# Tail schedule: output stores delayed by one unit on the sync engine, and the second normalisation moved ahead of the finishing sum on the vector engine

A Trainium2 kernel in raw Bass, reviewed for correctness before it was run.

## The reference

~~~python
import numpy as np
import jax
import jax.numpy as jnp
def _softmax(x, axis=-1):
    return jax.nn.softmax(x, axis=axis)
def _gelu(x):
    return jax.nn.gelu(x, approximate=True)
def _silu(x):
    return jax.nn.silu(x)
def _sigmoid(x):
    return jax.nn.sigmoid(x)
def _layernorm(x, axis=-1, eps=1e-05):
    m = jnp.mean(x, axis=axis, keepdims=True)
    v = jnp.var(x, axis=axis, keepdims=True)
    return (x - m) / jnp.sqrt(v + eps)
def _scatter_add(tgt, idx, src, axis=0):
    return tgt.at[idx].add(src)
def _segment_sum(src, seg, n):
    return jax.ops.segment_sum(src, seg, n)
kernel_name = 'mk_seq_preln_d1_jaxref_r8_4fbdae'
def setup_inputs(seed: int=0):
    np.random.seed(seed)
    _w = jnp.asarray
    def _L0_attn_setup():
        import jax, jax.numpy as jnp
        import numpy as np
        DIM = 128
        NHEAD = 16
        HEAD_DIM = DIM // NHEAD
        def _rotate_half(t):
            h = t.shape[-1] // 2
            return jnp.concatenate([-t[..., h:], t[..., :h]], axis=-1)
        key = jax.random.key(seed)
        ks = jax.random.split(key, 5)
        B, N = (4, 256)
        return {'x': jax.random.normal(ks[0], (B, N, DIM), dtype=jnp.float32), 'qkv_w': jax.random.normal(ks[1], (3 * DIM, DIM), dtype=jnp.float32) * 0.02, 'qkv_b': jax.random.normal(ks[2], (3 * DIM,), dtype=jnp.float32) * 0.02, 'proj_w': jax.random.normal(ks[3], (DIM, DIM), dtype=jnp.float32) * 0.02, 'proj_b': jax.random.normal(ks[4], (DIM,), dtype=jnp.float32) * 0.02}
    _L0_attn_in = _L0_attn_setup()
    def _L0_ffn_setup():
        import jax, jax.numpy as jnp
        import numpy as np
        B, S, H, E = (2, 1024, 128, 8)
        SCALE = 0.5
        key = jax.random.key(seed)
        k1, k2 = jax.random.split(key)
        x = jax.random.normal(k1, (B, S, H), dtype=jnp.float32)
        gate_w = jax.random.normal(k2, (E, H), dtype=jnp.float32) * 0.02
        coeff = SCALE * (1.0 + 0.05 * jnp.arange(E, dtype=jnp.float32))
        expert_w = coeff[:, None, None] * jnp.eye(H, dtype=jnp.float32)
        return {'x': x, 'gate_w': gate_w, 'expert_w': expert_w}
    _L0_ffn_in = _L0_ffn_setup()
    _d = {'L0_attn_x': _L0_attn_in['x'], 'L0_attn_qkv_w': _L0_attn_in['qkv_w'], 'L0_attn_qkv_b': _L0_attn_in['qkv_b'], 'L0_attn_proj_w': _L0_attn_in['proj_w'], 'L0_attn_proj_b': _L0_attn_in['proj_b'], 'L0_ffn_gate_w': _L0_ffn_in['gate_w'], 'L0_ffn_expert_w': _L0_ffn_in['expert_w']}
    _x0 = _d['L0_attn_x']
    _d['L0_attn_x'] = jax.random.normal(jax.random.fold_in(jax.random.key(seed), 1), (4, 1024, 128), dtype=_x0.dtype)
    del _x0
    return _d
def reference(L0_attn_x, L0_attn_qkv_w, L0_attn_qkv_b, L0_attn_proj_w, L0_attn_proj_b, L0_ffn_gate_w, L0_ffn_expert_w):
    def _L0_attn_ref(x, qkv_w, qkv_b, proj_w, proj_b):
        import jax, jax.numpy as jnp
        import numpy as np
        DIM = 128
        NHEAD = 16
        HEAD_DIM = DIM // NHEAD
        def _rotate_half(t):
            h = t.shape[-1] // 2
            return jnp.concatenate([-t[..., h:], t[..., :h]], axis=-1)
        B, N, D = x.shape
        H, hd = (NHEAD, HEAD_DIM)
        qkv = x @ qkv_w.T + qkv_b
        qkv = jnp.transpose(qkv.reshape(B, N, 3, H, hd), (2, 0, 3, 1, 4))
        q, k, v = (qkv[0], qkv[1], qkv[2])
        inv_freq = 1.0 / 10000.0 ** (jnp.arange(0, hd, 2, dtype=x.dtype) / hd)
        pos = jnp.arange(N, dtype=x.dtype)
        freqs = pos[:, None] * inv_freq[None, :]
        emb = jnp.concatenate([freqs, freqs], axis=-1)
        cos = jnp.cos(emb)[None, None, None]
        sin = jnp.sin(emb)[None, None, None]
        q = q * cos + _rotate_half(q) * sin
        k = k * cos + _rotate_half(k) * sin
        scale = hd ** (-0.5)
        attn = jnp.einsum('abhqd,abhkd->abhqk', q, k) * scale
        attn = jax.nn.softmax(attn, axis=-1)
        out = jnp.einsum('abhqk,bhkd->abhqd', attn, v)
        out = jnp.swapaxes(out, 1, 2).reshape(B, N, D)
        out = out @ proj_w.T + proj_b
        return out
    def _L0_ffn_ref(x, gate_w, expert_w):
        import jax, jax.numpy as jnp
        import numpy as np
        B, S, H, E = (2, 1024, 128, 8)
        SCALE = 0.5
        scores = jnp.einsum('bsh,eh->bse', x, gate_w)
        chosen = jnp.argmax(scores, axis=-1)
        onehot = jax.nn.one_hot(chosen, gate_w.shape[0], dtype=x.dtype)
        expert_out = jnp.einsum('bsh,efh->bsef', x, expert_w)
        return x + jnp.einsum('bsef,bse->bsf', expert_out, onehot)
    x = L0_attn_x
    x = x + _L0_attn_ref(_layernorm(x, axis=-1), L0_attn_qkv_w, L0_attn_qkv_b, L0_attn_proj_w, L0_attn_proj_b)
    x = x + _L0_ffn_ref(_layernorm(x, axis=-1), L0_ffn_gate_w, L0_ffn_expert_w)
    return x
_drawn_inputs = setup_inputs
def setup_inputs(seed=0):
    import zlib
    import numpy as np
    out = dict(_drawn_inputs(seed))
    spreads = {}
    factors = {'L0_attn_qkv_w': 8.0, 'L0_attn_qkv_b': 8.0, 'L0_attn_proj_w': 8.0, 'L0_attn_proj_b': 2.721}
    for name, (base, spread) in spreads.items():
        noise = np.random.default_rng([zlib.crc32(name.encode()), seed]).standard_normal(out[name].shape)
        drawn = base * np.exp(spread * noise) if base else spread * noise
        out[name] = jnp.asarray(drawn.astype(out[name].dtype))
    for name, factor in factors.items():
        out[name] = (out[name] * factor).astype(out[name].dtype)
    return out
~~~

## The kernel before

This version passed the check below.

Parts that the change does not touch are left out, as marked.

~~~python
import concourse.bass as bass
from concourse import mybir
from contextlib import ExitStack
P = 128
B, N, D = 4, 1024, 128
H, HD = 16, 8
E = 8
TILES = B * N // P
TPB = N // P
HALF = 512
UT = HALF // P
HEADS = B * H
SCALE = float(HD) ** -0.5
EPS = 1e-5
OR = HD + 1
CG = 32
Q_PARTS = [0, 1, 2, 0, 1, 0]
K_PARTS = [0, 0, 0, 1, 1, 2]
SPLITS = 3
PAIR = 2
SROWS = len(Q_PARTS) * PAIR * HD
BLOCK_AT = [K_PARTS.index(s) * PAIR * HD for s in range(SPLITS)]
GROUPS_C = P // HD
HALF_R = HALF // GROUPS_C
BLOCK = N // GROUPS_C
QH = 4
QUADS = HEADS // QH
STEPS = 32
LAG_S = 12
LUMP = 2
S_OFF = STEPS + LAG_S
V_OFF = S_OFF + LUMP + 1
T_DEN = V_OFF + STEPS + 8
T_PROJ, T_ROOT, T_GATES = 12, 15, 20
T_MAX = STEPS + 3
SLOTS = 8
EV = E // 2
def layer_kernel(nc, x, qkv_w, qkv_b, proj_w, proj_b, gate_w, expert_w, ident_rot_c, cos_c, sin_c, rank_c, mine_c, out, parts, max_rows, heads_t, rden_t):
    f32, bf16 = mybir.dt.float32, mybir.dt.bfloat16
    ALU, ACT, AX = mybir.AluOpType, mybir.ActivationFunctionType, mybir.AxisListType
    ctx = ExitStack()
    with ctx:
        def sb(name, shape, dt=f32):
            return ctx.enter_context(nc.sbuf_tensor(name, shape, dt))
        def pb(name, shape, dt=f32):
            return ctx.enter_context(nc.psum_tensor(name, shape, dt))
        def sem(name):
            return ctx.enter_context(nc.semaphore(name))
# ... lines 49 to 111 left out
        rstdt = sb("rstdt", [P, 2, UT])
        y_all = prob[:, 0:4, :, :].rearrange("p s a (b d) -> p (s a b) d", d=D)
        sel = prob[:, 4:6, :, :].rearrange("p s a (b d) -> p s (a b) d", d=D)
        sel2 = prob[:, 6:8, :, :].rearrange("p g a (b c d) -> p g (a b) c d", c=2, d=D)
# ... lines 116 to 139 left out
        t_at = [sem("attn_staged_even"), sem("attn_staged_odd")]
        t_an, t_y_ps = sem("attn_normalised"), sem("proj_in_psum")
        t_x1, t_bn, t_mv, t_std, t_rstd, t_z = sem("x1_made"), sem("t_bn_stats"), sem("t_mean_var"), sem("t_std"), sem("t_rstd"), sem("z_made")
        t_zt_ps, t_zt_sb, t_g_ps = sem("z_t_in_psum"), sem("z_t_in_sbuf"), sem("gate_in_psum")
        t_hit, t_best, t_rnk, t_brnk, t_oh = sem("best_hit"), sem("best_score"), sem("ranked"), sem("best_rank"), sem("onehot_made")
        t_x1z, t_e_ps, t_selV, t_selA = sem("x1_plus_z"), sem("experts_in_psum"), sem("selected_by_vector"), sem("selected_by_scalar")
        t_s4, t_s2, t_s1, t_out = sem("summed_to_4"), sem("summed_to_2"), sem("summed_to_1"), sem("out_made")
        s_ost = [sem("quad_stored_even"), sem("quad_stored_odd")]
        s_out = sem("out_stored")
        out_t = out.rearrange("b (t p) d -> p (b t) d", p=P)
        block = ctx.enter_context(nc.Block())
        def at(t, off, base, it):
            q, u = divmod(t - off, STEPS)
            if isinstance(base, int) and not 0 <= base + q < QUADS:
                return None, 0, 0, 0
            return base + q, q % 2, it + q // 2, u
        def turns(eng, turn, peel=1, between=()):
            turn(0, 0, 0, 2 * peel * STEPS)
# ... lines 158 to 165 left out
        def sums_at(rows, g):
            return rows.rearrange("c (j n) -> c j n", j=H)[:, bass.ds((g % (H // QH)) * QH, QH), bass.ds((g // (H // QH)) * BLOCK, BLOCK)]
        def need(eng, semaphore, count):
            if not isinstance(count, int) or count > 0:
                eng.wait_ge(semaphore, count)
        UNITS = TILES // UT
        LOADS = SPLITS * 2
        STATS = [(0, TPB), (TPB, TILES)]
        def units(eng, unit, peel=0):
            for n in range(2 * peel):
                unit(n, n % 2, 2)
            with eng.Fori(peel, UNITS // 2 - 1) as it:
                for g in range(2):
                    unit(it * 2 + g, g, 2)
            unit(UNITS - 2, 0, 1)
            unit(UNITS - 1, 1, 0)
        @block.sync
        def _(sp):
# ... lines 184 to 197 left out
            def park(f):
                for s in range(SPLITS):
                    for qk in range(2):
# ... lines 201 to 204 left out
                        else:
                            sp.wait_ge(s_lo, f * 2 + qk + 1)
                        sp.dma_start(parts[qk, s, :, bass.ds(f * HALF, HALF)], split_sb[:, qk, s, :]).then_inc(s_parts[qk], 16)
            def parked(units_done):
                for qk in range(2):
                    sp.wait_ge(s_parts[qk], 16 * SPLITS * (units_done + 1))
            def load_stack(qk, g, to, signal):
                cols = bass.ds((g // (H // QH)) * N, N)
                for s in range(SPLITS):
                    meets = SPLITS - s
                    for pair in range(2):
                        feats = bass.ds(((g % (H // QH)) * 2 + pair) * PAIR * HD, PAIR * HD)
                        src = parts[1, s:s + 1, feats, cols].broadcast_to((meets, PAIR * HD, N)) if qk else parts[0, 0:meets, feats, cols]
                        sp.dma_start(to[BLOCK_AT[s]:BLOCK_AT[s] + meets * PAIR * HD, pair, :], src).then_inc(signal, 16)
            def store_quad(g, par):
                tok = [((g % (H // QH)) * QH + j) * (N // QH) + (g // (H // QH)) * BLOCK for j in range(QH)]
                sp.wait_ge(s_o, g * 2 + 2)
                for j in range(QH):
                    sp.dma_start(heads_t[:, :, bass.ds(tok[j], BLOCK)].rearrange("c o r -> o c r"),
                                 o_sb[j * CG:j * CG + OR, par, :, :].rearrange("o h (c r) -> o (h c) r", r=BLOCK)).then_inc(s_ost[par], 16)
            def load_sums(g, par, k):
                sums = sums_at(heads_t[:, HD, :], g)
                sp.wait_ge(s_ost[par], 16 * QH * (k + 1))
                sp.dma_start(den[:, par, :], sums).then_inc(s_den, 16)
            def store_inverted(g, par):
                sp.dma_start(sums_at(rden_t, g), rden[:, par, :]).then_inc(s_rdst, 16)
            def feed(g, par, k, last=False):
                later = not isinstance(g, int) or g > 1
                if not last:
                    if isinstance(g, int) and g == 0:
                        sp.wait_ge(s_qpad, 1)
                        load_stack(0, g + 1, q_in, s_qin)
                        load_stack(1, g + 1, k_mx[:, 1 - par, :, :], s_kmx[1 - par])
                    else:
                        sp.wait_ge(s_qpad, g + 1)
                        load_stack(0, g + 1, q_in, s_qin)
                        sp.wait_ge(s_nat, g * STEPS * 2)
                        sp.wait_ge(s_kpad, g)
                        load_stack(1, g + 1, k_mx[:, 1 - par, :, :], s_kmx[1 - par])
                need(sp, s_sc, (g - 1) * STEPS)
                load_stack(0, g, q_sc[:, par, :, :], s_qsc[par])
                if later:
                    store_quad(g - 2, par)
                    load_sums(g - 2, par, k - 1)
                    sp.wait_ge(s_rd, g - 1)
                sp.wait_ge(s_mt_sb, g + 1)
                sp.dma_start(max_rows[par], ms_t[:, par, :]).then_inc(s_mdram, 16)
                sp.wait_ge(s_mdram, 16 * (g + 1))
                sp.dma_start(q_sc[SROWS:SROWS + PAIR * SPLITS, par, :, :].rearrange("r a n -> r (a n)"), max_rows[par].rearrange("(r c) q -> r (c q)", r=PAIR * SPLITS)).then_inc(s_mrow, 16)
                if later:
                    store_inverted(g - 2, par)
            for f in range(2):
                park(f)
            parked(2)
            sp.wait_ge(s_zeros, 1)
            load_stack(0, 0, q_in, s_qin)
            load_stack(1, 0, k_mx[:, 0, :, :], s_kmx[0])
            with sp.Fori(2, UNITS) as f:
                park(f)
            parked(UNITS)
            for g in range(2):
                feed(g, g, 0)
            with sp.Fori(1, QUADS // 2 - 1) as it:
                for g in range(2):
                    feed(it * 2 + g, g, it)
            for g in range(QUADS - 2, QUADS):
                feed(g, g % 2, QUADS // 2 - 1, g == QUADS - 1)
            def stage(n, g):
                tok = bass.ds(n * HALF, HALF)
                sp.dma_start(a_raw[:, g, :], heads_t[:, 0:HD, tok]).then_inc(t_at[g], 16)
                sp.dma_start(a_rden[:, g, :], rden_t[:, tok].rearrange("c (a n) -> c a n", a=1).broadcast_to((GROUPS_C, HD, HALF))).then_inc(t_at[g], 16)
            sp.wait_ge(s_rdst, 16 * (QUADS - 2))
            for n in range(2):
                stage(n, n)
            store_quad(QUADS - 2, 0)
            load_sums(QUADS - 2, 0, QUADS // 2 - 1)
            sp.wait_ge(s_rd, QUADS - 1)
            store_inverted(QUADS - 2, 0)
            for n in range(2, 4):
                sp.wait_ge(t_an, n - 1)
                stage(n, n % 2)
            store_quad(QUADS - 1, 1)
            load_sums(QUADS - 1, 1, QUADS // 2 - 1)
            def store(n, g, ahead):
                if isinstance(n, int) and n == 1:
                    sp.wait_ge(s_rd, QUADS)
                    store_inverted(QUADS - 1, 1)
                    sp.wait_ge(s_rdst, 16 * QUADS)
                if ahead == 2 and not (isinstance(n, int) and n < 2):
                    sp.wait_ge(t_an, n + 1)
                    stage(n + 2, g)
                sp.wait_ge(t_out, n + 1)
                sp.dma_start(out_t[:, bass.ds(n * UT, UT), :], y_all[:, bass.ds(n * UT, UT), :]).then_inc(s_out, 16)
            units(sp, store, 1)
            sp.wait_ge(s_out, 16 * UNITS)
        @block.gpsimd
        def _(pool):
            nc.gpsimd.memset(eps_c[:, :], EPS).then_inc(s_eps, 1)
            for qk in range(2):
                nc.gpsimd.memset(credit[:, qk:qk + 1], 0.0).then_inc(s_parts[qk], 16 * SPLITS)
            nc.gpsimd.memset(credit[:, 4:5], 0.0).then_inc(s_res, 2)
            nc.gpsimd.memset(zeros[:, :, :, :], 0.0)
            nc.gpsimd.memset(v_ring[:, :, :, :, :], 1.0)
            pool.wait_ge(s_wqkv, 48)
            nc.gpsimd.tensor_copy(ident_bf[:, :], ident).then_inc(s_idbf, 1)
            def residues(f, g, ahead):
                for qk in range(2):
                    pool.wait_ge(s_hi, f * 2 + qk + 1)
                    nc.gpsimd.tensor_tensor(res1[:, qk, :], rope[:, qk, :], split_sb[:, qk, 0, :], ALU.subtract).then_inc(s_res, 1)
                for qk in range(2):
                    pool.wait_ge(s_mid, f * 2 + qk + 1)
                    nc.gpsimd.tensor_tensor(split_sb[:, qk, 2, :], res1[:, qk, :], split_sb[:, qk, 1, :], ALU.subtract).then_inc(s_lo, 1)
            units(pool, residues)
            pool.wait_ge(s_v_sb, UNITS + 1)
            pool.wait_ge(s_rows, 48)
            pool.wait_ge(s_xn, UNITS)
            def values(g, p):
                need(pool, s_pv, (g - 1) * (STEPS // LUMP))
                nc.gpsimd.tensor_copy(v_ring[:, p, :, :, 0:HD], v_all[:, bass.ds((g // (H // QH)) * TPB, TPB), bass.ds((g % (H // QH)) * QH * HD, QH * HD)]
                                      .rearrange("p t (j d) -> p t j d", d=HD)).then_inc(s_vr, 1)
            def split_max(g, p):
                pool.wait_ge(s_neg, g + 1)
                need(pool, s_mt_ps, g - 1)
                high, middle, low = [msp[:, p, :, s, :, :] for s in range(SPLITS)]
                nc.gpsimd.tensor_tensor(high, mneg[:, p, :, :, :], zeros[:, :, :, :], ALU.subtract).then_inc(s_mh, 1)
                pool.wait_ge(s_mh, g + 1)
                nc.gpsimd.tensor_tensor(mres[:, p, :, :, :], mneg[:, p, :, :, :], high, ALU.subtract).then_inc(s_mr, 1)
                pool.wait_ge(s_mr, g + 1)
                nc.gpsimd.tensor_tensor(middle, mres[:, p, :, :, :], zeros[:, :, :, :], ALU.subtract).then_inc(s_mm, 1)
                pool.wait_ge(s_mm, g + 1)
                nc.gpsimd.tensor_tensor(low, mres[:, p, :, :, :], middle, ALU.subtract).then_inc(s_msp, 1)
            def only_mine(to, stack):
                for j in range(PAIR):
                    ins = nc.gpsimd.tensor_tensor(to[:, :, j, :], stack, mine[:, j:j + 1].rearrange("p (a b) -> p a b", a=1).broadcast_to((P, 2, N)), ALU.mult)
                return ins
            def quad(g, p, k, last=False):
                pool.wait_ge(s_kmx[p], 16 * LOADS * (k + 1))
                need(pool, s_sc, (g - 1) * STEPS)
                only_mine(k_sc[:, p, :, :, :], k_mx[:, p, :, :]).then_inc(s_kpad, 1)
                if not last:
                    pool.wait_ge(s_qin, 16 * LOADS * (g + 2))
                    need(pool, s_nat, g * STEPS * 2)
                    only_mine(q_mx[:, 1 - p, :, :, :], q_in[:, :, :]).then_inc(s_qpad, 1)
                values(g, p)
                split_max(g, p)
            nc.gpsimd.tensor_tensor(x_sb[:, :, :], x_sb[:, :, :], pb_row[:, :].rearrange("p (a d) -> p a d", a=1).broadcast_to((P, TILES, D)), ALU.add).then_inc(s_xb, 1)
            for p in range(2):
                quad(p, p, 0)
            with pool.Fori(1, QUADS // 2 - 1) as it:
                for p in range(2):
                    quad(it * 2 + p, p, it)
            for p in range(2):
                quad(QUADS - 2 + p, p, QUADS // 2 - 1, p == 1)
            def normalise(n, g):
                pool.wait_ge(t_at[g], 32 * ((n - g) // 2 + 1))
                nc.gpsimd.tensor_tensor(a_t[:, g, :], a_raw[:, g, :], a_rden[:, g, :], ALU.mult).then_inc(t_an, 1)
            def combine(n, g, ahead):
                need(pool, t_out, n - 1)
                for t in range(UT):
                    c = n * UT + t + 1
# ... lines 365 to 368 left out
                    nc.gpsimd.tensor_tensor(sel2[:, g, t, :, :], sel[:, t % 2, 0:2, :], sel[:, t % 2, 2:4, :], ALU.add).then_inc(t_s2, 1)
                    if t == 1 and ahead == 2:
                        normalise(n + 2, g)
            normalise(0, 0)
            normalise(1, 1)
            units(pool, combine, 1)
        @block.scalar
        def _(act):
# ... lines 377 to 381 left out
            def xt_copy(f, g):
                act.wait_ge(s_xt_ps, f + 1)
                nc.scalar.activation(xn_t[:, g, :], ps_m[:, :], ACT.Copy).then_inc(s_xt_sb, 1)
            def high_middle(f, g, ahead):
                if ahead:
                    xt_copy(f + 1, 1 - g)
                for qk in range(2):
# ... lines 389 to 396 left out
            roots(1)
            units(act, high_middle)
            act.wait_ge(s_tw_ps, 1)
            nc.scalar.activation(ew_t[:, :, :].rearrange("p e d -> p (e d)"), ps_s[0][:, :], ACT.Copy)
            nc.scalar.activation(pw_t[:, :], ps_s[1][:, 0:P], ACT.Copy)
            nc.scalar.activation(gw_t[:, :], ps_s[1][:, P:P + E], ACT.Copy).then_inc(s_tw_sb, 1)
            def turn(base, it, start, end):
                for t in range(start, end):
                    g, par, k, u = at(t, S_OFF, base, it)
                    if g is not None:
                        if u % LUMP == 0:
                            need(act, s_pv, g * (STEPS // LUMP) + u // LUMP - SLOTS // LUMP + 1)
                        act.wait_ge(s_sc, g * STEPS + u + 1)
                        nc.scalar.activation(prob[:, u % SLOTS, :, :].rearrange("p a q -> p (a q)"), ps_s[u % 2][:, :], ACT.Exp, scale=SCALE).then_inc(s_exp, 1)
                    g, par, k, u = at(t, T_MAX, base, it)
                    if g is not None and u == 0:
                        act.wait_ge(s_mt_ps, g + 1)
                        need(act, s_mdram, 16 * (g - 1))
                        nc.scalar.activation(ms_t[:, par, :], ps_mt, ACT.Copy).then_inc(s_mt_sb, 1)
                    g, par, k, u = at(t, V_OFF + 1, base, it)
                    if g is not None and u % (STEPS // 2) == STEPS // 2 - LUMP:
                        half = u // (STEPS // 2)
                        act.wait_ge(s_pv, (g * 2 + half + 1) * (STEPS // 2 // LUMP))
# ... lines 420 to 424 left out
            def z_copy(n, g):
                act.wait_ge(t_zt_ps, n + 1)
                nc.scalar.activation(z_t[:, g, :], ps_m[:, :], ACT.Copy).then_inc(t_zt_sb, 1)
            def select(n, g, t):
                act.wait_ge(t_e_ps, n * UT + t + 1)
                act.wait_ge(t_oh, n + 1)
# ... lines 431 to 433 left out
                ins.then_inc(t_selA, 1)
            def tail_unit(n, g, ahead):
                for t in range(UT - 1):
                    select(n, g, t)
                if ahead:
                    z_copy(n + 1, 1 - g)
                select(n, g, UT - 1)
                if ahead == 2:
                    root(n + 2, g)
            def first_copy():
                z_copy(0, 0)
                root(1, 1)
            turns(act, turn, 1, [(T_ROOT, lambda: root(0, 0)), (T_GATES, first_copy)])
            units(act, tail_unit, 1)
        @block.vector
        def _(dve):
# ... lines 450 to 454 left out
            def statistics(c):
                first, end = STATS[c]
                dve.wait_ge((s_x0, s_x)[c], 16)
                with dve.Fori(first // UT, end // UT) as it:
                    for t in range(UT):
                        nc.vector.bn_stats(bn6[:, bass.ds(it * UT + t, 1), :].rearrange("p a s -> p (a s)"), x_sb[:, bass.ds(it * UT + t, 1), :].rearrange("p a d -> p (a d)")).then_inc(s_bn, 1)
                dve.wait_ge(s_bn, end)
                for t in range(first, end):
# ... lines 463 to 466 left out
            def normalise(f, g):
                for t in range(UT):
                    c = f * UT + t
                    ins = nc.vector.tensor_scalar(xn[:, g, t, :], x_sb[:, bass.ds(c, 1), :].rearrange("p a d -> p (a d)"),
                                                  mv[:, bass.ds(c, 1), 0:1].rearrange("p a s -> p (a s)"), rstd[:, bass.ds(c, 1)], ALU.subtract, ALU.mult)
                ins.then_inc(s_xn, 1)
            def rotate(f, g, ahead):
                if ahead:
                    normalise(f + 1, 1 - g)
                for qk in range(2):
                    n = f * 2 + qk
                    dve.wait_ge(s_qk_ps, n + 1)
                    for a, table in ((0, cos_t), (1, sin_t)):
                        to = rc[:, qk, a, :] if qk else rc[:, qk, a, :].rearrange("p (c r) -> p r c", r=HALF_R)
                        src, tab = ps_s[qk][:, a * HALF:(a + 1) * HALF], table[:, g * HALF:(g + 1) * HALF]
                        if not qk:
                            src, tab = src.rearrange("p (r c) -> p r c", r=HALF_R), tab.rearrange("p (r c) -> p r c", r=HALF_R)
                        ins = nc.vector.scalar_tensor_tensor(to, src, b_qk[:, a, qk:qk + 1], tab, ALU.add, ALU.mult)
                    ins.then_inc(s_rc, 1)
                    dve.wait_ge(s_rc, n + 1 + 2)
                    dve.wait_ge(s_res, n + 1)
                    nc.vector.tensor_tensor(rope[:, qk, :], rc[:, qk, 0, :], rc[:, qk, 1, :], ALU.add).then_inc(s_rope, 1)
                dve.wait_ge(s_v_ps, f + 1)
                nc.vector.tensor_tensor(v_all[:, bass.ds(f * UT, UT), :], ps_o[:, :].rearrange("p (t d) -> p t d", t=UT),
                                        vb_row[:, :].rearrange("p (a d) -> p a d", a=1).broadcast_to((P, UT, D)), ALU.add).then_inc(s_v_sb, 1)
            statistics(0)
            normalise(0, 0)
            dve.wait_ge(s_wt_ps, 1)
            nc.vector.tensor_copy(w_t[:, 0:4, :].rearrange("p c d -> p (c d)"), ps_nat[0][:, :])
            nc.vector.tensor_copy(w_t[:, 4, :], ps_nat[1][:, 0:P])
            nc.vector.tensor_copy(b_qk[:, :, :].rearrange("p a b -> p (a b)"), ps_nat[1][:, P:P + 4]).then_inc(s_wt_sb, 1)
            statistics(1)
            dve.wait_ge(s_const, 48)
            units(dve, rotate)
            dve.wait_ge(s_rows, 48)
            dve.wait_ge(s_qin, 16 * LOADS)
            for j in range(PAIR):
                ins = nc.vector.tensor_scalar(q_mx[:, 0, :, j, :], q_in[:, :, :], mine[:, j:j + 1], None, ALU.mult)
            ins.then_inc(s_qpad, 1)
            def invert(g, par):
                dve.wait_ge(s_den, 16 * (g + 1))
                need(dve, s_rdst, 16 * (g - 1))
                nc.vector.reciprocal(rden[:, par, :], den[:, par, :]).then_inc(s_rd, 1)
            def turn(base, it, start, end):
                for t in range(start, end):
                    g, par, k, u = at(t, 0, base, it)
                    if g is not None:
                        if u == 0:
                            need(dve, s_neg, g - 1)
                        pair, half, tile = u % 2, u // 2 % 2, u // 4
                        for j in range(2):
                            n = u * 2 + j
                            dve.wait_ge(s_nat, g * STEPS * 2 + n + 1)
                            nc.vector.tensor_reduce(mx[:, par, j, pair, tile, half:half + 1], banks_mx[n % 3][:, :], AX.X, ALU.max).then_inc(s_mx, 1)
                        if u == STEPS - 1:
                            dve.wait_ge(s_mx, (g + 1) * STEPS * 2)
                            need(dve, s_msp, g - 1)
                            nc.vector.tensor_reduce(mneg[:, par, :, :, :], mx[:, par, :, :, :, :], AX.X, ALU.max, negate=True).then_inc(s_neg, 1)
                    g, par, k, u = at(t, T_DEN, base, it)
                    if g is not None and u == 0 and not (isinstance(g, int) and g == QUADS - 1):
                        invert(g, par)
            def residual(n, g):
                dve.wait_ge(t_y_ps, n + 1)
                nc.vector.tensor_tensor(x1[:, g, :, :], ps_nat[0][:, :].rearrange("p (t d) -> p t d", t=UT), x_sb[:, bass.ds(n * UT, UT), :], ALU.add).then_inc(t_x1, 1)
                dve.wait_ge(t_x1, n + 1)
                for t in range(UT):
                    nc.vector.bn_stats(bn6t[:, g, t, :], x1[:, g, t, :]).then_inc(t_bn, 1)
                dve.wait_ge(t_bn, n * UT + UT)
                nc.vector.memset(credit[:, 5:6], 0.0)
                for t in range(UT):
                    nc.vector.bn_aggr(mvt[:, g, t, :], bn6t[:, g, t, :]).then_inc(t_mv, 1)
            def second_norm(n, g):
                dve.wait_ge(t_std, n + 1)
                nc.vector.reciprocal(rstdt[:, g, :], stdt[:, g, :]).then_inc(t_rstd, 1)
                dve.wait_ge(t_rstd, n + 1)
                for t in range(UT):
                    ins = nc.vector.tensor_scalar(z[:, g, t, :], x1[:, g, t, :], mvt[:, g, t, 0:1], rstdt[:, g, t:t + 1], ALU.subtract, ALU.mult)
                ins.then_inc(t_z, 1)
                dve.wait_ge(t_z, n + 1)
                nc.vector.tensor_tensor(x1z[:, g, :, :], x1[:, g, :, :], z[:, g, :, :], ALU.add).then_inc(t_x1z, 1)
            def choose(n, g):
                gate = ps_m[:, 0:UT * E].rearrange("p (t e) -> p t e", e=E)
                over = (P, UT, E)
                dve.wait_ge(t_g_ps, n + 1)
                nc.vector.tensor_reduce(best[:, g, :], gate, AX.X, ALU.max).then_inc(t_best, 1)
                dve.wait_ge(t_best, n + 1)
                nc.vector.tensor_tensor(hit[:, g, :, :], gate, best[:, g, :].rearrange("p (t a) -> p t a", a=1).broadcast_to(over), ALU.is_equal).then_inc(t_hit, 1)
                dve.wait_ge(t_hit, n + 1)
                nc.vector.tensor_tensor(rnk[:, g, :, :], hit[:, g, :, :], rank[:, :, :], ALU.mult).then_inc(t_rnk, 1)
                dve.wait_ge(t_rnk, n + 1)
                nc.vector.tensor_reduce(brnk[:, g, :], rnk[:, g, :, :], AX.X, ALU.max).then_inc(t_brnk, 1)
                dve.wait_ge(t_brnk, n + 1)
                nc.vector.tensor_tensor(onehot[:, g, :, :], rnk[:, g, :, :], brnk[:, g, :].rearrange("p (t a) -> p t a", a=1).broadcast_to(over), ALU.is_equal).then_inc(t_oh, 1)
            def select(n, g, t):
                dve.wait_ge(t_e_ps, n * UT + t + 1)
                dve.wait_ge(t_oh, n + 1)
                need(dve, t_s2, n * UT + t - 1)
                nc.vector.tensor_tensor(sel[:, t % 2, 0:EV, :], ps_s[t % 2][:, 0:EV * D].rearrange("p (e d) -> p e d", d=D),
                                        onehot[:, g, t, 0:EV].rearrange("p (e a) -> p e a", a=1).broadcast_to((P, EV, D)), ALU.mult).then_inc(t_selV, 1)
            def finish(n, g):
                dve.wait_ge(t_s2, n * UT + UT)
                nc.vector.tensor_tensor(sel2[:, g, :, 0, :], sel2[:, g, :, 0, :], sel2[:, g, :, 1, :], ALU.add).then_inc(t_s1, 1)
                dve.wait_ge(t_s1, n + 1)
                dve.wait_ge(t_x1z, n + 1)
                nc.vector.tensor_tensor(y_all[:, bass.ds(n * UT, UT), :], sel2[:, g, :, 0, :], x1z[:, g, :, :], ALU.add).then_inc(t_out, 1)
            def tail_unit(n, g, ahead):
                if isinstance(n, int) and n == 1:
                    invert(QUADS - 1, 1)
                select(n, g, 0)
                if not isinstance(n, int) or n > 0:
                    finish(n - 1, 1 - g)
                select(n, g, 1)
                if ahead:
                    second_norm(n + 1, 1 - g)
                select(n, g, 2)
                if ahead == 2:
                    residual(n + 2, g)
                select(n, g, 3)
                if ahead:
                    choose(n + 1, 1 - g)
            def first_unit():
                dve.wait_ge(s_xb, 1)
                residual(0, 0)
                second_norm(0, 0)
                choose(0, 0)
                residual(1, 1)
            turns(dve, turn, 2, [(T_PROJ, first_unit)])
            units(dve, tail_unit, 1)
            finish(UNITS - 1, 1)
        @block.tensor
        def _(pe):
            mm = nc.tensor.matmul
            pe.wait_ge(s_wqkv, 48)
            id_rot = ident_rot[:, :, :].rearrange("p a f -> p (a f)")
            for qk in range(2):
                mm(ps_nat[0][:, qk * 2 * P:(qk + 1) * 2 * P], w_nat[:, qk, :], id_rot, start=True, stop=True)
            mm(ps_nat[1][:, 0:P], w_nat[:, 2, :], ident, start=True, stop=True)
            for a in range(2):
                ins = mm(ps_nat[1][:, P + 2 * a:P + 2 * a + 2], ident_rot[:, a, :], b_cols[:, :], start=True, stop=True)
            ins.then_inc(s_wt_ps, 1)
            def tokens_t(f, g):
                pe.wait_ge(s_xn, f + 1)
                for t in range(UT):
                    ins = nc.tensor.transpose(ps_m[:, t * P:(t + 1) * P], xn[:, g, t, :], ident)
                ins.then_inc(s_xt_ps, 1)
            def project(f, g, ahead):
                pe.wait_ge(s_xt_sb, f + 1)
                for qk in range(2):
                    pe.wait_ge(s_rc, f * 2 + qk + 1)
                    for a in range(2):
                        ins = mm(ps_s[qk][:, a * HALF:(a + 1) * HALF], w_t[:, 2 * qk + a, :], xn_t[:, g, :], start=True, stop=True)
                    ins.then_inc(s_qk_ps, 1)
                    if ahead and qk == 0:
                        tokens_t(f + 1, 1 - g)
                pe.wait_ge(s_v_sb, f + 1)
                for t in range(UT):
                    ins = mm(ps_o[:, t * P:(t + 1) * P], xn_t[:, g, t * P:(t + 1) * P], w_t[:, 4, :], start=True, stop=True)
                ins.then_inc(s_v_ps, 1)
            tokens_t(0, 0)
            pe.wait_ge(s_wt_sb, 1)
            units(pe, project)
            pe.wait_ge(s_rc, 2 * UNITS + 2)
            pe.wait_ge(s_v_sb, UNITS + 1)
            pe.wait_ge(s_idbf, 1)
            pe.wait_ge(s_wtail, 48)
            for e in range(E):
                nc.tensor.transpose(ps_s[0][:, e * P:(e + 1) * P], ew_nat[:, e, :], ident)
            nc.tensor.transpose(ps_s[1][:, 0:P], pw_nat[:, :], ident)
            nc.tensor.transpose(ps_s[1][:, P:P + E], gw_nat[:, :], ident_rot[0:E, 0, 0:E]).then_inc(s_tw_ps, 1)
            MAX_ROWS_AFTER = (T_MAX - STEPS) * 2 - 1
            q_by_c = q_sc[:, :, :, :].rearrange("p g a (u c r) -> p g a c u r", u=2, r=HALF_R)
            def turn(base, it, start, end):
                for t in range(start, end):
                    g, par, k, u = at(t, 0, base, it)
                    if g is not None:
                        pair, half, tile = u % 2, u // 2 % 2, u // 4
                        if u == 0:
                            pe.wait_ge(s_kmx[par], 16 * LOADS * (k + 1))
                            pe.wait_ge(s_qpad, g + 1)
                        for j in range(2):
                            n = u * 2 + j
                            before = n - 3 if n >= 3 else (-1, -3, -2)[n]
                            need(pe, s_mx, g * STEPS * 2 + before + 1)
                            if n == MAX_ROWS_AFTER + 3:
                                need(pe, s_mt_sb, g)
                            mm(banks_mx[n % 3][:, :], q_mx[:, par, pair, j, tile * P:(tile + 1) * P], k_mx[:, par, pair, half * HALF:(half + 1) * HALF],
                               start=True, stop=True).then_inc(s_nat, 1)
                    g, par, k, u = at(t, S_OFF, base, it)
                    if g is not None:
                        pair, tile, half = u % 2, u // 2 % TPB, u // (2 * TPB)
                        if u == 0:
                            pe.wait_ge(s_qsc[par], 16 * LOADS * (k + 1))
                            pe.wait_ge(s_kpad, g + 1)
                            pe.wait_ge(s_mrow, 16 * (g + 1))
                            if isinstance(g, int) and g == 0:
                                pe.wait_ge(s_tw_sb, 1)
                        need(pe, s_exp, g * STEPS + u - 1)
# ... lines 664 to 667 left out
                    g, par, k, u = at(t, V_OFF, base, it)
                    if g is not None and u % LUMP == 0:
                        half = u // (STEPS // 2)
                        if u == 0:
# ... lines 672 to 681 left out
                    g, par, k, u = at(t, T_MAX, base, it)
                    if g is not None and u == 0:
                        pe.wait_ge(s_msp, g + 1)
                        if not (isinstance(g, int) and g == QUADS - 1):
                            pe.wait_ge(s_mx, (g + 1) * STEPS * 2 + MAX_ROWS_AFTER + 1)
                        nc.tensor.transpose(ps_mt, msp[:, par, :, :, :, :].rearrange("p j s a t -> p (j s a t)"), ident_bf[:, :]).then_inc(s_mt_ps, 1)
            def attn_proj(n, g):
                pe.wait_ge(t_an, n + 1)
                need(pe, t_x1, n)
                for t in range(UT):
# ... lines 692 to 704 left out
            def experts(n, g, t):
# ... lines 706 to 710 left out
                ins.then_inc(t_e_ps, 1)
            def tail_unit(n, g, ahead):
                for t in range(UT - 1):
                    experts(n, g, t)
                if ahead:
                    z_transpose(n + 1, 1 - g)
                if ahead == 2:
                    attn_proj(n + 2, g)
                experts(n, g, UT - 1)
                if ahead:
                    gates(n + 1, 1 - g)
            def first_gates():
# ... lines 723 to 725 left out
            turns(pe, turn, 1, [(T_PROJ, lambda: attn_proj(0, 0)), (T_GATES, first_gates)])
            units(pe, tail_unit, 1)
_INS = ["L0_attn_x", "L0_attn_qkv_w", "L0_attn_qkv_b", "L0_attn_proj_w", "L0_attn_proj_b", "L0_ffn_gate_w", "L0_ffn_expert_w"]
def _constants():
# ... lines 730 to 737 left out
    rank = np.tile(np.arange(E, 0, -1, dtype=np.float32), (P, UT, 1))
# ... lines 739 to 741 left out
    mine[r, whose] = 1.0
    return {"ident_rot": id_rot, "cos": np.cos(angle, dtype=np.float32), "sin": np.sin(angle, dtype=np.float32), "rank": rank, "mine": mine}
def kernel(**inputs):
    import numpy as _np
# ... lines 746 to 754 left out
    for name, a in arrays.items():
        args.append(nc.dram_tensor(name, a.shape, _mybir.dt.float32, kind="ExternalInput").ap())
    out = nc.dram_tensor("out_0", (B, N, D), _mybir.dt.float32, kind="ExternalOutput").ap()
    parts = nc.dram_tensor("parts", (2, SPLITS, D, B * N), _mybir.dt.bfloat16).ap()
    max_rows = nc.dram_tensor("max_rows", (2, QH * SPLITS * TPB, P), _mybir.dt.bfloat16).ap()
    heads_t = nc.dram_tensor("heads_t", (GROUPS_C, OR, B * N), _mybir.dt.float32).ap()
    rden_t = nc.dram_tensor("rden_t", (GROUPS_C, B * N), _mybir.dt.float32).ap()
    layer_kernel(nc, *args, out, parts, max_rows, heads_t, rden_t)
    r = _run(nc, [arrays], core_ids=[0])
    return r.results[0]["out_0"]
~~~

## The change

The edit shortens the dependency chain of the tail, where projection, second layernorm and expert selection run unit by unit. On the sync engine, the attention rows for unit n+2 are staged before the store of unit n-1, so that store's wait on `t_out` no longer holds back this load. On the vector engine, `second_norm(n + 1)` moves ahead of `finish(n - 1)`, so the tensor engine gets z earlier. The residual sum x1+z becomes `skip`, kept behind `finish` because both use the same slot of `x1z`.

~~~diff
--- before.py
+++ after.py
@@ -284,19 +284,24 @@
                 sp.wait_ge(t_an, n - 1)
                 stage(n, n % 2)
             store_quad(QUADS - 1, 1)
             load_sums(QUADS - 1, 1, QUADS // 2 - 1)
-            def store(n, g, ahead):
+            def store(n):
+                sp.wait_ge(t_out, n + 1)
+                sp.dma_start(out_t[:, bass.ds(n * UT, UT), :], y_all[:, bass.ds(n * UT, UT), :]).then_inc(s_out, 16)
+            def move(n, g, ahead):
+                if isinstance(n, int) and n == 0:
+                    return
+                if ahead == 2 and not (isinstance(n, int) and n == 1):
+                    sp.wait_ge(t_an, n + 1)
+                    stage(n + 2, g)
+                store(n - 1)
                 if isinstance(n, int) and n == 1:
                     sp.wait_ge(s_rd, QUADS)
                     store_inverted(QUADS - 1, 1)
                     sp.wait_ge(s_rdst, 16 * QUADS)
-                if ahead == 2 and not (isinstance(n, int) and n < 2):
-                    sp.wait_ge(t_an, n + 1)
-                    stage(n + 2, g)
-                sp.wait_ge(t_out, n + 1)
-                sp.dma_start(out_t[:, bass.ds(n * UT, UT), :], y_all[:, bass.ds(n * UT, UT), :]).then_inc(s_out, 16)
-            units(sp, store, 1)
+            units(sp, move, 1)
+            store(UNITS - 1)
             sp.wait_ge(s_out, 16 * UNITS)
         @block.gpsimd
         def _(pool):
             nc.gpsimd.memset(eps_c[:, :], EPS).then_inc(s_eps, 1)
@@ -541,8 +546,9 @@
                 dve.wait_ge(t_rstd, n + 1)
                 for t in range(UT):
                     ins = nc.vector.tensor_scalar(z[:, g, t, :], x1[:, g, t, :], mvt[:, g, t, 0:1], rstdt[:, g, t:t + 1], ALU.subtract, ALU.mult)
                 ins.then_inc(t_z, 1)
+            def skip(n, g):
                 dve.wait_ge(t_z, n + 1)
                 nc.vector.tensor_tensor(x1z[:, g, :, :], x1[:, g, :, :], z[:, g, :, :], ALU.add).then_inc(t_x1z, 1)
             def choose(n, g):
                 gate = ps_m[:, 0:UT * E].rearrange("p (t e) -> p t e", e=E)
@@ -572,13 +578,15 @@
             def tail_unit(n, g, ahead):
                 if isinstance(n, int) and n == 1:
                     invert(QUADS - 1, 1)
                 select(n, g, 0)
+                if ahead:
+                    second_norm(n + 1, 1 - g)
+                select(n, g, 1)
                 if not isinstance(n, int) or n > 0:
                     finish(n - 1, 1 - g)
-                select(n, g, 1)
                 if ahead:
-                    second_norm(n + 1, 1 - g)
+                    skip(n + 1, 1 - g)
                 select(n, g, 2)
                 if ahead == 2:
                     residual(n + 2, g)
                 select(n, g, 3)
@@ -587,8 +595,9 @@
             def first_unit():
                 dve.wait_ge(s_xb, 1)
                 residual(0, 0)
                 second_norm(0, 0)
+                skip(0, 0)
                 choose(0, 0)
                 residual(1, 1)
             turns(dve, turn, 2, [(T_PROJ, first_unit)])
             units(dve, tail_unit, 1)
~~~

## The check

The check is the build for the chip, then a run in the instruction-level simulator with its race detector on. The run must end, and the outputs must be finite and agree with the reference within bounds. The ways it can end:

A. it passes
B. a data race: two accesses to the same memory (SBUF, PSUM or DRAM) that nothing orders, a PSUM bank conflict among them
C. a semaphore race: a wait that different increments can meet, or an increment or clear that is not ordered with a wait and can change what the wait sees
D. deadlock or hang: instructions wait on each other for ever, whether the build finds the cycle, the simulator stops, or the run times out
E. NaN or inf turns up in an output or on the way
F. wrong values: finite, but they differ from the reference by more than the check allows
G. a read of memory that was never written or still holds another tile's data, or an access out of bounds
H. the build refuses the kernel: no space, an operand or instruction that the hardware rules do not allow, or a check of the builder such as low-precision accumulation
I. the chip stops the program with an error

## The review, before the run

**Store count and indices.** `units(sp, move, 1)` visits n = 0, 1, the loop values 2 to 5, then 6 and 7. `move(0)` returns. Moves 1 to 7 store units 0 to 6, and the trailing `store(UNITS - 1)` stores unit 7. That is eight stores, so `sp.wait_ge(s_out, 16 * UNITS)` is met exactly. Each store waits for `t_out` ≥ n+1. The loop index `n - 1` is at least 1, and `finish(n - 1, ...)` already uses that form of index.

**Staging.** Moves 2 to 5 stage units 4 to 7; units 0 to 3 are staged earlier. Overwriting `a_raw[:, g]` and `a_rden[:, g]` is guarded by `sp.wait_ge(t_an, n + 1)`. Each stage adds 32 to `t_at[g]`. The next stage of that parity is issued only after Pool has consumed the previous one, so no wait can be met by the wrong increments.

**DRAM.** Unit n holds heads 2n and 2n+1. Units 4 and 5 therefore need quad 14, and units 6 and 7 need quad 15. `load_sums` waits for both `s_ost` parities before the moves start. `move(1)` waits for `s_rdst` = 256 before `stage(4)` is issued. Safe.

**Deadlock.**
- `store(0)` needs `finish(0)`, which is in vector `tail_unit(1)` behind `invert(QUADS - 1, 1)`. That needs `load_sums(15)`, which is issued before any move.
- `finish(0)` needs `combine(0)`, which needs `stage(2)`, already issued.
- In general, `move(n)` needs `finish(n-2)` before it stages n+2. `finish(n-2)` is in `tail_unit(n-1)`, and `combine(n)` consumes the stage later.
- `second_norm(n+1)` needs `root(n+1)`, which Scalar runs at the end of its unit n-1. Nothing there needs vector work from after `select(n, g, 0)`.
- `select(n, g, 1)` already waits for `t_s2` ≥ 4n, the same count `finish(n-1)` waits for. Moving `finish` behind it adds no new dependency on `t_s2`, and the `t_e_ps` wait there, for `experts(n, g, 1)`, does not need `finish(n-1)`.

**z, rstdt, x1.** z(n+1) overwrites z(n-1). The transpose of z(n-1) precedes its gates, and `choose(n-1)` waits for `t_g_ps`. `skip(n-1)` read that slot two units earlier, with vector waits on later vector results in between. `skip` waits for `t_z` before it reads z. `residual(n+2)` writes the other slot of `x1`.

**sel2 and y_all.** Pool's reuse of `sel2` still waits for `t_out` ≥ n-1. `y_all` slices are disjoint per unit.

**PSUM.** `z_transpose(n+1)` still sits behind `experts(n, g, 2)` in tensor order, and no bank assignment changes. The arithmetic is the same, so numerics do not move.

**Least trusted: x1z.** The last instruction of `finish(n-1, 1-g)` reads `x1z[:, 1-g]`. The next vector instruction, in `skip(n+1, 1-g)`, writes that slot. The wait between them, `t_z` ≥ n+2, concerns z instructions issued before `finish`, so it does not prove that the read has completed.

In the old order, the `t_rstd` and `t_z` waits came from instructions issued after `finish`, so they did prove it. Only the vector engine's program order now separates this read and write. A detector that wants a completed semaphore for same-engine write-after-read would report a race here. `need(dve, s_neg, g - 1)` before `mx` is reused shows a more cautious style elsewhere.

The hazard is write-after-read on one in-order queue. The Trainium skill, "VectorE: DVE Perf Modes", measures staleness only for read-after-write. Every read-after-write here keeps its wait: `t_rstd`, `t_z`, `t_s1`, `t_x1z`. The values are therefore right, and program order probably satisfies the detector.

Chances: A 0.54, B 0.36, C 0.02, D 0.04, E 0.005, F 0.015, G 0.005, H 0.01, I 0.005.

Forecast: A

## The result

The version failed with a data race.

~~~text
RaceCondition: Single-core race (core 0)
WRITE(x1z) without proper synchronization with prior op READ(x1z) which is DVE instruction #1285, but this WRITE is only synchronized with DVE instructions through #1284.
Prior Instruction I-3707 : DVE TensorTensor wait:S[x1_plus_z]>=1 out=[dt.float32@prob_set:[[8192, 128], [1, 512]]] in=[dt.float32@prob_set+6144:[[8192, 128], [256, 4], [1, 128]], dt.float32@x1z_set:[[1024, 128], [1, 512]]] op=AluOpType.add  update:S[out_made]++1
Current Instruction I-3709 : DVE TensorTensor wait:S[z_made]>=3 out=[dt.float32@x1z_set:[[1024, 128], [1, 512]]] in=[dt.float32@res1_set:[[1024, 128], [1, 512]], dt.float32@xn_set:[[1024, 128], [1, 512]]] op=AluOpType.add  update:S[x1_plus_z]++1
~~~

## The repair

A later version passed the same check. Against the failing version:

~~~diff
--- before.py
+++ after.py
@@ -543,18 +543,19 @@
             def second_norm(n, g):
                 dve.wait_ge(t_std, n + 1)
                 nc.vector.reciprocal(rstdt[:, g, :], stdt[:, g, :]).then_inc(t_rstd, 1)
                 dve.wait_ge(t_rstd, n + 1)
                 for t in range(UT):
                     ins = nc.vector.tensor_scalar(z[:, g, t, :], x1[:, g, t, :], mvt[:, g, t, 0:1], rstdt[:, g, t:t + 1], ALU.subtract, ALU.mult)
                 ins.then_inc(t_z, 1)
             def skip(n, g):
                 dve.wait_ge(t_z, n + 1)
+                need(dve, t_out, n - 1)
                 nc.vector.tensor_tensor(x1z[:, g, :, :], x1[:, g, :, :], z[:, g, :, :], ALU.add).then_inc(t_x1z, 1)
             def choose(n, g):
                 gate = ps_m[:, 0:UT * E].rearrange("p (t e) -> p t e", e=E)
                 over = (P, UT, E)
                 dve.wait_ge(t_g_ps, n + 1)
                 nc.vector.tensor_reduce(best[:, g, :], gate, AX.X, ALU.max).then_inc(t_best, 1)
                 dve.wait_ge(t_best, n + 1)
                 nc.vector.tensor_tensor(hit[:, g, :, :], gate, best[:, g, :].rearrange("p (t a) -> p t a", a=1).broadcast_to(over), ALU.is_equal).then_inc(t_hit, 1)
                 dve.wait_ge(t_hit, n + 1)
~~~

## Why

The fault is in the vector engine's use of the `x1z` slot, at the border between `finish` and the new `skip`. The message can be placed exactly. The prior instruction waits for `x1_plus_z` ≥ 1, so it is the last instruction of `finish(0, 0)`, with `dve.wait_ge(t_x1z, n + 1)` at n = 0. The current one waits for `z_made` ≥ 3, so it is `skip(2, 0)`. Both occur in the peeled `tail_unit(1, 1, 2)`, and both name slot 0 of `x1z`.

In the failing version that trip issues, in order on the vector engine:

1. `invert(QUADS - 1, 1)`, then `select(1, 1, 0)`.
2. `second_norm(2, 0)`, whose last z instruction raises `t_z` to 3.
3. `select(1, 1, 1)`.
4. `finish(0, 0)`: the `sel2` add raises `t_s1`. After waiting for `t_s1` ≥ 1 and `t_x1z` ≥ 1, the `y_all` add reads `x1z[:, 0]` and raises `t_out` to 1.
5. `skip(2, 0)`: waits for `t_z` ≥ 3, then writes `x1z[:, 0]`.

The wait in step 5 concerns an instruction issued before `finish`. It says nothing about the `y_all` add. The strongest completion the engine has observed is the `t_s1` wait inside `finish`, which covers the `sel2` add just ahead. That fits the message: the read is #1285 and the write is synchronised only through #1284. The engine's program order is not counted as ordering.

Before the change the same write stood at the end of `second_norm(n + 1, ...)`, after `finish(n - 1, ...)`. Its reciprocal and z instructions were issued after the read. The waits on `t_rstd` and `t_z` for those later instructions therefore covered the read too. Moving the normalisation ahead of `finish` took that cover away, although the write itself stayed behind the read.

The repair adds one line to `skip`: `need(dve, t_out, n - 1)`. `finish(m)` raises `t_out` to m + 1 when it completes. The previous reader of the slot written by `skip(n)` is `finish(n - 2)`, which raises `t_out` to n - 1, exactly the awaited count. For n = 2 that is 1. For n = 0 and n = 1 the count is not positive and `need` emits nothing, which is right because no earlier `finish` has read the slot. For n = 7 it is 6, raised by `finish(5)`. In each case the awaited `finish` stands earlier in the same queue, so the wait cannot close a cycle.

This cures the ordering rather than hiding it: the write now starts only after the reading instruction has signalled completion. Nothing else in the repair differs from the failing version. The sync engine's `move` and `store` stay as they were and pass, so they have nothing to do with the fault. The earlier `second_norm` also stays and passes once the cover that its move removed is replaced.

The evidence does not settle whether the unordered version would have computed wrong values. The failing run stopped at the race and shows no output comparison.

## On a chip

Nothing shown establishes harm on a chip. The skill page "VectorE: DVE Perf Modes" measures stale data between consecutive vector instructions for read-after-write without a semaphore, while this is a write after a read on one in-order queue, which it does not measure. The checker's objection is certain; damage on hardware is open and was not run.

## The review in hindsight

The review found the fault and named B's cause exactly: the `x1z` slot, the read in `finish`, the write in `skip`, and a `t_z` wait that concerns earlier instructions. It even explained why the old order was covered, then chose A with B at 0.36.

The step that went wrong is "program order probably satisfies the detector". That was assumed, on the ground that the hazard is write-after-read on an in-order queue. A page about what the hardware does was used to predict what the race detector accepts.

The code held some evidence, and the review cited it only as "a more cautious style elsewhere". In `need(dve, s_neg, g - 1)`, the semaphore is raised by the vector instruction that reads `mx`, and the waiter is the vector engine about to overwrite `mx`. That is a wait for a same-engine write-after-read and nothing else, in a version that passed. It was a sign, though a weak one, that this check wants a completion wait in this case: the `s_mx` wait before the next quad's `mneg` already covers that read. With the missing wait already located, and nothing cited that passes on program order alone, the forecast should have been B.

"The values are therefore right" was also stronger than the run can support.

## What to carry to other kernels

When instructions on one engine are reordered, list every buffer slot that is read and later rewritten there, and name the wait that proves the read complete. A wait whose increment comes from an instruction issued before the reader on the same engine proves nothing about the read, so moving the producer of an awaited semaphore ahead of the reader can silently remove the cover. This race detector did not accept the vector engine's program order for this write after a read; a wait on the reader's own completion semaphore satisfied it here.
